# A change to a kernel

A Trainium2 kernel in raw Bass. Each change is traced through the code before it is run; then its result is given, and at the end why.

## The inputs

From the reference program:

~~~python
kernel_name = 'mk_gnn_preln_d2_gnn_r32_e38fb3'
~~~

The reference program's inputs, by name, type and shape:

~~~text
x: float32 [3125, 128]
src: int32 [103125]
dst: int32 [103125]
edge_type_8: int32 [103125]
L0_gnn_W_l1: float32 [128, 128]
L0_gnn_W_r1: float32 [128, 128]
L0_gnn_b1: float32 [128]
L0_gnn_W_l2: float32 [128, 128]
L0_gnn_W_r2: float32 [128, 128]
L0_gnn_b2: float32 [128]
L1_gnn_w1: float32 [8, 128, 128]
L1_gnn_sl1: float32 [128, 128]
L1_gnn_b1: float32 [128]
L1_gnn_w2: float32 [8, 128, 128]
L1_gnn_sl2: float32 [128, 128]
L1_gnn_b2: float32 [128]
~~~

## The kernel

This version passes the check below. Parts that the changes do not touch are left out, as marked.

~~~python
from contextlib import ExitStack
import concourse.bass as bass
from concourse import mybir
F32 = mybir.dt.float32
BF16 = mybir.dt.bfloat16
I32 = mybir.dt.int32
ALU = mybir.AluOpType
ACT = mybir.ActivationFunctionType
AX = mybir.AxisListType
P = 128
D = 128
NODES = 3125
NA, NB = 125, 25
EDGES = 103125
K = -(-EDGES // P)
TAIL = EDGES - (P - 1) * K
RELS = 8
GROUP = 31
SLOTS = 2
TURNS = K // (GROUP * SLOTS)
SUBS = [(0, 8), (8, 8), (16, 8), (24, 7)]
BLK = 5
BLKS = NB // BLK
HI, LO = 49, 64
CLASSES = NODES + 1
REC = 4
EMPTY_ROW = P * K
LN_EPS = 1e-5
NORM_EPS = 1e-12
CREDIT = SLOTS * GROUP
EDGE_CONSTS, CONSTS = 5, 14
N_WEIGHTS = 4 * 2 + 2 + 2
assert K == GROUP * SLOTS * TURNS and NA * NB == NODES and SUBS[-1][0] + SUBS[-1][1] == GROUP
class Steps:
    def __init__(self):
        self.base, self.here, self.i, self.per = 0, 0, None, 0
    def loop(self, i, per):
        self.base, self.here, self.i, self.per = self.base + self.here, 0, i, per
    def end_loop(self, turns):
        assert self.here == self.per, (self.here, self.per)
        self.base, self.here, self.i = self.base + turns * self.per, 0, None
    def next(self):
        self.here += 1
        return self.base + self.here if self.i is None else self.i * self.per + (self.base + self.here)
def build(nc, x, src, dst, edge_type_8, W_l1, W_r1, sb1, W_l2, W_r2, sb2, w1, sl1, rb1, w2, sl2, rb2, out):
    with ExitStack() as ctx:
        def sb(name, shape, dt=F32):
            return ctx.enter_context(nc.sbuf_tensor(name, shape, dt))
        def sem(name):
            return ctx.enter_context(nc.semaphore(name))
        def scratch(name, shape, dt=F32):
            return nc.dram_tensor(name, shape, dt).ap()
# ... lines 53 to 58 left out
        src_t = sb("src_t", [P, K], I32)
        dst_t = sb("dst_t", [P, K], I32)
        typ_t = sb("typ_t", [P, K], I32)
        prev_last = sb("prev_last", [P, 1], I32)
        dst_hi = sb("dst_hi", [P, K], I32)
        dst_lo = sb("dst_lo", [P, K], I32)
        rel_idx = sb("rel_idx", [P, K], I32)
        same = sb("same", [P, K])
        idx_ring = sb("idx_ring", [P, SLOTS, GROUP], I32)
        ring = sb("ring", [P, SLOTS, GROUP, D])
        spare = ring[:, 0, :, :].rearrange("p k d -> p (k d)")
# ... lines 70 to 74 left out
        ends = sb("ends", [NA, NB, D])
# ... lines 76 to 79 left out
        hit_w = sb("hit_w", [P, K * REC])
# ... lines 81 to 86 left out
        hot_hi = sb("hot_hi", [P, GROUP, HI], BF16)
        hot_lo = sb("hot_lo", [P, GROUP, LO], BF16)
# ... lines 89 to 91 left out
        ident = sb("ident", [P, P])
        ones = sb("ones", [P, P])
        upper = sb("upper", [HI, HI])
        hist = sb("hist", [HI, LO])
        cum = sb("cum", [HI, LO])
# ... lines 97 to 102 left out
        passes_last = sb("passes_last", [P, 1])
        passes_w = sb("passes_w", [P, P])
        passes_b = sb("passes_b", [P, P])
        scr1 = sb("scr1", [P, K])
        unsorted_p = sb("unsorted_p", [P, 2])
        unsorted_i = sb("unsorted_i", [1, 1], I32)
        carry_t = sb("carry_t", [P, P])
# ... lines 110 to 113 left out
        agg = sb("agg", [NA, BLK, D])
# ... lines 115 to 117 left out
        cen = sb("cen", [NA, BLK, D])
        h_t = sb("h_t", [NA, BLK, D])
        h_tr = sb("h_tr", [P, BLK, P])
        res = sb("res", [NA, BLK, D])
        st = sb("st", [NA, 4, BLK])
        eps_c = sb("eps_c", [NA, 1])
        xt_out = sb("xt_out", [NA, BLK, RELS * D])
        w_l = [None, sb("w_l1", [D, D]), sb("w_l2", [D, D])]
        w_self = [sb(f"w_self{t}", [D, D]) for t in range(4)]
        b_self = [sb(f"b_self{t}", [NA, D]) for t in range(4)]
        w_rel = [None, None, sb("w_rel2", [D, RELS, D]), sb("w_rel3", [D, RELS, D])]
        ps = ctx.enter_context(nc.psum_tensor("ps", [P, 8, 512], F32))
        flat = ps[:, :, :].rearrange("p b n -> p (b n)")
        ps_c = flat[:, 0:BLK * P].rearrange("p (j n) -> p j n", n=P)
        ps_t = flat[:, 1024:1024 + BLK * P].rearrange("p (j n) -> p j n", n=P)
        ps_o = flat[:, 2048:2048 + BLK * P].rearrange("p (j n) -> p j n", n=P)
        ps_xa, ps_xb = ps[:, 6, :], ps[:, 7, :]
        ps_hist = ps[0:HI, 6, 0:LO]
        ps_seen = flat[:, 0:CLASSES]
        ps_small = ps[:, 7, 0:8]
        edges_in = sem("edges_in")
# ... lines 139 to 157 left out
        records_in = sem("records_in")
        edges_sorted = sem("edges_sorted")
        idx_ready = sem("idx_ready")
        idx_staged = sem("idx_staged")
        group_begun = sem("group_begun")
        landed = [[sem(f"landed{s}{q}") for q in range(len(SUBS))] for s in range(SLOTS)]
        scan_done = sem("scan_done")
        stored = [sem(f"stored{s}") for s in range(SLOTS)]
        hot_ready = sem("hot_ready")
        hist_part = sem("hist_part")
        hist_added = sem("hist_added")
        base_ready = sem("base_ready")
        tot_ready = sem("tot_ready")
# ... lines 171 to 176 left out
        passes_bc = sem("passes_bc")
# ... lines 178 to 185 left out
        agg_ready = sem("agg_ready")
# ... lines 187 to 191 left out
        h_ready = sem("h_ready")
        h_t_full = sem("h_t_full")
        h_t_sb = sem("h_t_sb")
# ... lines 195 to 201 left out
        res_out = sem("res_out")
        def run_idx(l):
            return src_t if l < 2 else rel_idx
        def pipeline(eng, turn, steps=None, per=0):
            turn(0, None)
            with eng.Fori(0, BLKS - 1) as u:
                if steps:
                    steps.loop(u, per)
                turn(u + 1, u)
                if steps:
                    steps.end_loop(BLKS - 1)
            turn(None, BLKS - 1)
        def unsorted(eng):
            eng.wait_ge(check_int, 1)
            return eng.value_load(unsorted_i[:, :], min_val=0, max_val=P * K)
        block = ctx.enter_context(nc.Block())
        @block.sync
        def _(sp):
# ... lines 220 to 242 left out
            def store_runs(l, first=0, last=TURNS):
                rows = run_rows[l][0:P * K, :].rearrange("(p k) d -> p k d", k=K)
                with sp.Fori(first, last) as i:
                    for s in range(SLOTS):
                        for k0, kn in SUBS:
                            at = s * GROUP + k0
                            sp.wait_ge(scan_done, i * (SLOTS * GROUP) + (CREDIT + K * l + at + kn))
                            sp.dma_start(rows[:, bass.ds(i * (SLOTS * GROUP) + at, kn), :],
# ... lines 251 to 290 left out
                sp.wait_ge(table_out[t], 16 * BLKS + 1)
            sp.wait_ge(zero_out, 64)
            for s in range(SLOTS):
                sp.wait_ge(stored[s], 16 * len(SUBS) * TURNS * 4 + 1)
            for j in range(BLK):
                sp.wait_ge(xt_stored[j], 16 * BLKS * 2 + 1)
        @block.gpsimd
        def _(pool):
            made = Steps()
            def const(instruction):
                instruction.then_inc(consts_ready, 1)
                pool.wait_ge(consts_ready, made.next())
# ... lines 303 to 321 left out
                                     pattern=[[1, P]], channel_multiplier=-1))
            const(pool.affine_select(out=after_w[:, :], in_=ones[:, :], compare_op=ALU.is_ge, fill=0.0, base=0,
                                     pattern=[[-1, P]], channel_multiplier=1))
            assert made.here == CONSTS
            def gather_runs(l):
                with pool.Fori(0, TURNS) as i:
                    for s in range(SLOTS):
                        g = i * SLOTS + s
                        pool.wait_ge(idx_staged, g + (SLOTS * TURNS * l + 1))
                        pool.wait_ge(stored[s], i * (16 * len(SUBS)) + (16 * len(SUBS) * TURNS * l + 1))
                        pool.wait_ge(scan_done, g * GROUP + (CREDIT + K * l - GROUP + SUBS[0][1]))
                        pool.sem_inc(group_begun, 1)
                        for q, (k0, kn) in enumerate(SUBS):
                            for k in range(k0, k0 + kn):
                                pool.indirect_dma_start(
                                    out=ring[:, s, k, :], out_offset=None, in_=table[l],
                                    in_offset=bass.IndirectOffsetOnAxis(ap=idx_ring[:, s, k:k + 1], axis=0),
                                ).then_inc(landed[s][q], 16)
            def gather_ends(l):
                for s in range(SLOTS):
                    pool.wait_ge(stored[s], 16 * len(SUBS) * TURNS * (l + 1) + 1)
                if l == 0:
                    pool.wait_ge(zero_out, 64)
                    pool.wait_ge(idx_in, 16)
                else:
                    pool.wait_ge(agg_ready, BLKS * l + 1)
                for b in range(NB):
                    i, j = b // BLK, b % BLK
                    if i:
                        pool.wait_ge(end_row[j], 16 * (BLKS * l + i))
                    pool.indirect_dma_start(
                        out=ends[:, b, :], out_offset=None, in_=run_rows[l],
                        in_offset=bass.IndirectOffsetOnAxis(ap=end_idx[:, b:b + 1], axis=0),
                    ).then_inc(end_row[j], 16)
# ... lines 356 to 376 left out
        def _(act):
            def stage_idx(l):
                with act.Fori(0, TURNS) as i:
                    for s in range(SLOTS):
                        g = i * SLOTS + s
                        act.wait_ge(scan_done, g * GROUP + (K * l + CREDIT - GROUP))
                        act.copy(idx_ring[:, s, :], run_idx(l)[:, bass.ds(g * GROUP, GROUP)]).then_inc(idx_staged, 1)
            def blocks(t):
                per, base = {0: (1, 0), 1: (1, BLKS), 2: (2, 2 * BLKS)}.get(t, (0, 0))
                def copy_products(before, tiles):
                    for j in tiles:
                        m = before * BLK + (NB * (t - 2) + j)
                        act.wait_ge(xt_stored[j], before * 16 + (16 * BLKS * (t - 2) + 1))
                        for half, (full, copied) in enumerate(((xta_full, xta_sb), (xtb_full, xtb_sb))):
                            act.wait_ge(full, m + 1)
                            act.copy(xt_out[:, j, half * 512:half * 512 + 512],
                                     ps[0:NA, 6 + half, :]).then_inc(copied, 1)
                def root(k, r, layer_norm):
                    act.wait_ge(sq_ready, k * per + (base + r + 1))
                    if layer_norm:
                        act.activation(st[:, 2, :], st[:, 1, :], ACT.Sqrt, bias=eps_c[:, :],
                                       scale=1.0 / D).then_inc(root_ready, 1)
                    else:
                        act.activation(st[:, 2, :], st[:, 1, :], ACT.Sqrt).then_inc(root_ready, 1)
                def turn(k, before):
                    products = t >= 2 and before is not None
                    if products:
                        copy_products(before, (0,))
                    if k is not None and t in (1, 2):
                        act.wait_ge(agg_t_full, k + (BLKS * (t - 1) + 1))
                        act.copy(agg_t[:, :, 0:NA], ps_t[:, :, 0:NA]).then_inc(agg_t_sb, 1)
                    if products:
                        copy_products(before, (1, 2))
                    if k is not None and t in (0, 1, 2):
                        root(k, 0, t == 0)
                    if products:
                        copy_products(before, (3,))
                    if k is not None and t == 2:
                        root(k, 1, True)
                    if products:
                        copy_products(before, (4,))
                    if k is not None:
                        act.wait_ge(h_t_full, k + (BLKS * t + 2))
                        act.copy(h_tr[:, :, 0:NA], ps_t[:, :, 0:NA]).then_inc(h_t_sb, 1)
                pipeline(act, turn)
            act.wait_ge(consts_ready, CONSTS)
            blocks(0)
            with act.If(unsorted(act) != 0):
                act.wait_ge(edges_sorted, 1)
            act.wait_ge(edges_in, 16 * 7)
            stage_idx(0)
            blocks(1)
            stage_idx(1)
            blocks(2)
            act.wait_ge(idx_ready, 1)
            stage_idx(2)
            blocks(3)
            stage_idx(3)
        @block.tensor
        def _(pe):
            def count_before():
                chunks = [(c, min(512, CLASSES - c)) for c in range(0, CLASSES, 512)]
                def add(weights, start):
                    for c, width in chunks:
                        mm = pe.matmul(ps_seen[:, c:c + width], weights[:, :], hot[:, c:c + width],
                                       start=start, stop=True, skip_group_check=True)
                    return mm
                pe.wait_ge(sort_begun, 1)
                add(before_w, True).then_inc(seen_cleared, 1)
                with pe.Fori(0, K) as i:
                    pe.wait_ge(hot_made, i + 1)
                    add(before_w, False).then_inc(ranked, 1)
                    pe.wait_ge(rank_read, i + 1)
                    add(after_w, False).then_inc(counted, 1)
            def hist_groups():
                with pe.Fori(0, TURNS) as i:
                    for s in range(SLOTS):
                        g = i * SLOTS + s
                        pe.wait_ge(hot_ready, g * 2 + 2)
                        pe.wait_ge(hist_added, g + 1)
                        for k in range(GROUP):
                            mm = pe.matmul(ps_hist, hot_hi[:, k, :], hot_lo[:, k, :],
                                           start=(k == 0), stop=(k == GROUP - 1))
                        mm.then_inc(hist_part, 1)
                pe.wait_ge(tot_ready, 1)
                pe.matmul(ps_small[0:HI, 0:1], upper[:, :], cum[:, LO - 1:LO],
                          start=True, stop=True).then_inc(base_ready, 1)
            def carries(l):
                pe.wait_ge(last_copied, l + 1)
                pe.transpose(ps_t[:, 0, :], last_rows[:, :], ident[:, :]).then_inc(last_t, 1)
                pe.wait_ge(carry_scanned, l + 1)
                pe.transpose(ps_t[:, 1, :], carry_t[:, :], ident[:, :]).then_inc(carry_back, 1)
                pe.wait_ge(carry_split, l + 1)
# ... lines 470 to 527 left out
                count_before()
                pe.wait_ge(edges_sorted, 1)
            pe.wait_ge(passes_ready, 1)
            pe.matmul(ps_c[:, 0, :], passes_w[:, :], ident[:, :], start=True, stop=True).then_inc(passes_bc, 1)
            hist_groups()
            for t in range(1, 5):
                carries(t - 1)
                if t == 1:
                    pe.wait_ge(span_ready, 1)
                blocks(t)
        @block.vector
        def _(dve):
            v = Steps()
            def step(instruction):
                instruction.then_inc(vec, 1)
                dve.wait_ge(vec, v.next())
            def over(column):
                return column.unsqueeze(2).broadcast_to([NA, BLK, D])
            def blocks(t):
                op = ALU.max if t < 3 else ALU.add
                def turn(k, before):
                    roots = {0: (1, 0), 1: (1, BLKS), 2: (2, 2 * BLKS)}.get(t)
                    if k is not None:
                        tiles = bass.ds(k * BLK, BLK)
# ... lines 552 to 564 left out
                                          b_self[t][:, :].unsqueeze(1).broadcast_to([NA, BLK, D]),
                                          ALU.add).then_inc(self_sb, 1)
                        dve.wait_ge(self_sb, before + (BLKS * t + 2))
                    if k is None:
                        return
                    if t in (1, 2):
                        dve.wait_ge(prod_full, n)
                        step(dve.tensor_tensor(o_t[:, :, :], ps_o[0:NA, :, :], selfs, ALU.add))
                        step(dve.tensor_tensor(sq_t[:, :, :], o_t[:, :, :], o_t[:, :, :], ALU.mult))
                        dve.tensor_reduce(st[:, 1, :], sq_t[:, :, :], AX.X, ALU.add).then_inc(sq_ready, 1)
                        dve.wait_ge(root_ready, k * roots[0] + (roots[1] + 1))
                        step(dve.tensor_scalar(st[:, 3, :], st[:, 2, :], NORM_EPS, None, ALU.max))
# ... lines 577 to 611 left out
            def one_hots(g):
                dve.wait_ge(hist_part, g + 1)
                for hot, part, n in ((hot_hi, dst_hi, HI), (hot_lo, dst_lo, LO)):
                    dve.tensor_tensor(hot[:, :, :],
                                      part[:, bass.ds(g * GROUP, GROUP)].unsqueeze(2).broadcast_to([P, GROUP, n]),
                                      iota_f[:, 0:n].unsqueeze(1).broadcast_to([P, GROUP, n]),
                                      ALU.is_equal).then_inc(hot_ready, 1)
            def scan_group(l, i, s):
                g = i * SLOTS + s
                for q, (k0, kn) in enumerate(SUBS):
                    dve.wait_ge(landed[s][q], i * (16 * kn) + 16 * kn * (TURNS * l + 1))
                    for k in range(k0, k0 + kn):
                        before = ring[:, s, k - 1, :] if k else ring[:, 1 - s, GROUP - 1, :]
                        at = g * GROUP + k
                        dve.wait_ge(scan_done, at + (CREDIT + K * l))
                        dve.scalar_tensor_tensor(out=ring[:, s, k, :], in0=before,
                                                 scalar=same[:, bass.ds(at, 1)], in1=ring[:, s, k, :],
                                                 op0=ALU.mult, op1=ALU.max if l < 2 else ALU.add).then_inc(scan_done, 1)
            def scan_runs(l, first, last):
                with dve.Fori(first, last) as i:
                    for s in range(SLOTS):
                        scan_group(l, i, s)
            def keep_last(l):
                dve.wait_ge(scan_done, CREDIT + K * (l + 1))
                dve.tensor_copy(last_rows[:, :], ring[:, SLOTS - 1, GROUP - 1, :]).then_inc(last_copied, 1)
            def count_groups(g):
                for c in (g * 2, g * 2 + 1):
                    one_hots(c)
                    dve.wait_ge(hist_part, c + 2)
                    dve.tensor_tensor(hist[:, :], hist[:, :], ps_hist, ALU.add).then_inc(hist_added, 1)
                    dve.wait_ge(hist_added, c + 2)
            def scan_first_layer():
                half = TURNS // 2
                assert TURNS == 2 * half + 1 and SLOTS == 2
                with dve.Fori(0, half) as i:
                    for s in range(SLOTS):
                        count_groups(i * SLOTS + s)
                        scan_group(0, i, s)
                count_groups(half * SLOTS)
                node_bounds()
                scan_group(0, half, 0)
                scan_group(0, half, 1)
                spans()
                scan_runs(0, half + 1, TURNS)
            def node_bounds():
                step(dve.tensor_tensor_scan(cum[:, :], ones[0:HI, 0:LO], hist[:, :], 0.0, ALU.mult, ALU.add))
                dve.sem_inc(tot_ready, 1)
                dve.wait_ge(base_ready, 1)
                step(dve.tensor_copy(hist_base[:, :], ps_small[0:HI, 0:1]))
                step(dve.tensor_scalar(cum[:, :], cum[:, :], hist_base[:, :], -1.0, ALU.add, ALU.add))
                step(dve.scalar_tensor_tensor(out=hist_tmp[:, :], in0=cum[:, :], scalar=1.0, in1=hist[:, :],
                                              op0=ALU.add, op1=ALU.subtract))
                step(dve.tensor_scalar(hist_new[:, :], cum[:, :], -1.0, float(EMPTY_ROW), ALU.mult, ALU.add))
                step(dve.scalar_tensor_tensor(out=hist_new[:, :], in0=hist[:, :], scalar=0.0, in1=hist_new[:, :],
                                              op0=ALU.is_equal, op1=ALU.mult))
                dve.tensor_tensor(hist_idx[:, :], hist_new[:, :], cum[:, :], ALU.add).then_inc(bounds_ready, 1)
            def spans():
                dve.wait_ge(bounds_in, 32)
                step(dve.tensor_scalar(hit, end_b, hi_edge[:, :], None, ALU.is_lt))
                step(dve.scalar_tensor_tensor(out=hit, in0=end_b, scalar=lo_edge[:, :], in1=hit,
                                              op0=ALU.is_ge, op1=ALU.mult))
                dve.scalar_tensor_tensor(out=span[:, :, :].rearrange("p b a -> p a b"),
                                         in0=start_b.rearrange("p (a b) -> p a b", b=NB),
                                         scalar=lo_edge[:, :],
                                         in1=hit.rearrange("p (a b) -> p a b", b=NB),
                                         op0=ALU.is_lt, op1=ALU.mult).then_inc(span_ready, 1)
            def carries(l):
                dve.wait_ge(last_t, l + 1)
                dve.tensor_tensor_scan(carry_t[:, 1:P], passes_b[:, 0:P - 1], ps_t[:, 0, 0:P - 1], 0.0,
                                       ALU.mult, ALU.max if l < 2 else ALU.add).then_inc(carry_scanned, 1)
                dve.wait_ge(carry_back, l + 1)
                step(dve.tensor_copy(carry_parts[:, 0, :], ps_t[:, 1, :]))
                step(dve.tensor_tensor(carry[:, :], ps_t[:, 1, :], carry_parts[:, 0, :], ALU.subtract))
                step(dve.tensor_copy(carry_parts[:, 1, :], carry[:, :]))
                step(dve.tensor_tensor(carry_r[:, :], carry[:, :], carry_parts[:, 1, :], ALU.subtract))
                dve.tensor_copy(carry_parts[:, 2, :], carry_r[:, :]).then_inc(carry_split, 1)
# ... lines 688 to 729 left out
                         hist_added, counted, record_free, self_sb, *stored, *xt_stored):
                dve.sem_inc(free, 1)
            dve.sem_inc(scan_done, CREDIT)
            step(dve.memset(ring[:, SLOTS - 1, GROUP - 1, :], 0.0))
            step(dve.memset(hist[:, :], 0.0))
            step(dve.memset(carry_t[:, 0:1], 0.0))
            step(dve.memset(same[:, 0:1], 0.0))
            step(dve.memset(record[:, :], 0))
            blocks(0)
            dve.wait_ge(consts_ready, CONSTS)
            dve.wait_ge(edges_in, 16 * 7)
            step(dve.tensor_tensor(scr1[:, 0:K - 1], dst_t[:, 1:K], dst_t[:, 0:K - 1], ALU.is_lt))
            step(dve.tensor_reduce(unsorted_p[:, 0:1], scr1[:, 0:K - 1], AX.X, ALU.add))
            step(dve.tensor_tensor(unsorted_p[:, 1:2], dst_t[:, 0:1], prev_last[:, :], ALU.is_lt))
            dve.tensor_tensor(unsorted_p[:, 0:1], unsorted_p[:, 0:1], unsorted_p[:, 1:2], ALU.add).then_inc(unsorted_ready, 1)
            dve.wait_ge(check_sum, 1)
            dve.tensor_copy(unsorted_i[:, :], ps_small[0:1, 0:1]).then_inc(check_int, 1)
            with dve.If(unsorted(dve) != 0):
                sort_edges()
            step(dve.tensor_tensor(same[:, 1:K], dst_t[:, 1:K], dst_t[:, 0:K - 1], ALU.is_equal))
            step(dve.tensor_scalar(dst_hi[:, :], dst_t[:, :], 6, None, ALU.logical_shift_right))
            step(dve.tensor_scalar(dst_lo[:, :], dst_t[:, :], LO - 1, None, ALU.bitwise_and))
            dve.scalar_tensor_tensor(out=rel_idx[:, :], in0=src_t[:, :], scalar=float(RELS), in1=typ_t[:, :],
                                     op0=ALU.mult, op1=ALU.add).then_inc(idx_ready, 1)
            step(dve.tensor_tensor(passes[:, :], dst_t[:, 0:1], prev_last[:, :], ALU.is_equal))
            step(dve.tensor_copy(passes_last[:, :], dst_t[:, K - 1:K]))
            step(dve.scalar_tensor_tensor(out=passes[:, :], in0=dst_t[:, 0:1], scalar=passes_last[:, :],
                                          in1=passes[:, :], op0=ALU.is_equal, op1=ALU.mult))
            dve.tensor_scalar(passes_w[:, :], ones[:, :], passes[:, :], None, ALU.mult).then_inc(passes_ready, 1)
            dve.wait_ge(passes_bc, 1)
            step(dve.tensor_copy(passes_b[:, :], ps_c[:, 0, :]))
            for l in range(4):
                if l == 0:
                    scan_first_layer()
                else:
                    scan_runs(l, 0, TURNS)
                keep_last(l)
                carries(l)
                blocks(l + 1)
INPUTS = ["x", "src", "dst", "edge_type_8", "L0_gnn_W_l1", "L0_gnn_W_r1", "L0_gnn_b1", "L0_gnn_W_l2", "L0_gnn_W_r2",
          "L0_gnn_b2", "L1_gnn_w1", "L1_gnn_sl1", "L1_gnn_b1", "L1_gnn_w2", "L1_gnn_sl2", "L1_gnn_b2"]
def kernel(**inputs):
# ... lines 772 to 776 left out
    for name in INPUTS:
        a = np.ascontiguousarray(inputs[name])
        arrays[f"in_{name}"] = a
        args.append(nc.dram_tensor(f"in_{name}", a.shape, mybir.dt.from_np(a.dtype), kind="ExternalInput").ap())
    out = nc.dram_tensor("out", (NODES, D), F32, kind="ExternalOutput").ap()
# ... lines 782 to 784 left out
~~~

## The check

Each version is built for the chip and then run in the instruction-level simulator with its race detector on. The run must end, and the outputs must be finite and agree with the reference within bounds. A version can fail by a data race, a semaphore race, a deadlock, NaN or inf, wrong values, a read of memory that it has not written, or a refusal by the build. The simulator fills memory that was never written with NaN and refuses most reads of bytes that still belong to an earlier tile. The race detector takes semaphore waits and drains, with what follows from them, as order. Queue order serves between TensorE's matmuls and transposes, except in the row-tile case below; on another engine it does not order a compute instruction's write after an earlier compute instruction's read, whatever the distance. It also counts as data races, when nothing orders them, two engines on one PSUM bank and 32-partition quadrant, reads included; two matmuls from different row tiles of one tiling mode into one bank and quadrant; and two Pool instructions in which different Q7 cores both read or both write the same 16 partitions, the cores being counted from each operand's start partition. A wait on an engine's compute instruction covers its earlier compute instructions. Most reads of SBUF or PSUM bytes last written under another tensor's name are refused, padding included.

## Change 1, to the kernel above

~~~diff
--- before.py
+++ after.py
@@ -18,7 +18,13 @@
 GROUP = 31
 SLOTS = 2
 TURNS = K // (GROUP * SLOTS)
-SUBS = [(0, 8), (8, 8), (16, 8), (24, 7)]
+PE_STEPS = 6
+PE_FIRST = GROUP - PE_STEPS
+LANDS = {"max": [(0, 4), (4, 4), (8, 4), (12, 4), (16, 4), (20, 5)], "sum": [(0, 8), (8, 8), (16, 8), (24, 7)]}
+STORES = {"max": [(0, 8), (8, 8), (16, 9), (25, 6)], "sum": [(0, 8), (8, 8), (16, 8), (24, 7)]}
+KIND = ["max", "max", "sum", "sum"]
+GROUPS = K // GROUP
+HALF = TURNS // 2
 BLK = 5
 BLKS = NB // BLK
 HI, LO = 49, 64
@@ -28,9 +34,10 @@
 LN_EPS = 1e-5
 NORM_EPS = 1e-12
 CREDIT = SLOTS * GROUP
-EDGE_CONSTS, CONSTS = 5, 14
+N_STORES = 4
+EDGE_CONSTS, CONSTS = 5, 16
 N_WEIGHTS = 4 * 2 + 2 + 2
-assert K == GROUP * SLOTS * TURNS and NA * NB == NODES and SUBS[-1][0] + SUBS[-1][1] == GROUP
+assert K == GROUP * SLOTS * TURNS and NA * NB == NODES and GROUPS == TURNS * SLOTS and TURNS == 2 * HALF + 1
 class Steps:
     def __init__(self):
         self.base, self.here, self.i, self.per = 0, 0, None, 0
@@ -63,7 +70,7 @@
         dst_hi = sb("dst_hi", [P, K], I32)
         dst_lo = sb("dst_lo", [P, K], I32)
         rel_idx = sb("rel_idx", [P, K], I32)
-        same = sb("same", [P, K])
+        same = typ_t[:, :].bitcast(F32)
         idx_ring = sb("idx_ring", [P, SLOTS, GROUP], I32)
         ring = sb("ring", [P, SLOTS, GROUP, D])
         spare = ring[:, 0, :, :].rearrange("p k d -> p (k d)")
@@ -103,7 +110,6 @@
         passes_last = sb("passes_last", [P, 1])
         passes_w = sb("passes_w", [P, P])
         passes_b = sb("passes_b", [P, P])
-        scr1 = sb("scr1", [P, K])
         unsorted_p = sb("unsorted_p", [P, 2])
         unsorted_i = sb("unsorted_i", [1, 1], I32)
         carry_t = sb("carry_t", [P, P])
@@ -118,10 +124,18 @@
         cen = sb("cen", [NA, BLK, D])
         h_t = sb("h_t", [NA, BLK, D])
         h_tr = sb("h_tr", [P, BLK, P])
-        res = sb("res", [NA, BLK, D])
+        res = cen
         st = sb("st", [NA, 4, BLK])
+        xt_out = sb("xt_out", [NA, BLK, RELS * D])
+        h_parts = xt_out[:, :, :].rearrange("p j c -> p (j c)").bitcast(BF16)[:, 0:NB * 3 * D] \
+            .rearrange("p (b c d) -> p b c d", b=NB, c=3)
+        src_hot = ends[:, :, :].rearrange("p b d -> p (b d)").bitcast(BF16) \
+            .rearrange("p (o b e) -> p o b e", o=2, b=NB)
+        tile_no = sb("tile_no", [NA, NB, P], BF16)
+        lane_base = sb("lane_base", [NA, 1])
+        src_off = sb("src_off", [NA, PE_STEPS, P], BF16)
+        src_cols = sb("src_cols", [P, SLOTS, PE_STEPS])
         eps_c = sb("eps_c", [NA, 1])
-        xt_out = sb("xt_out", [NA, BLK, RELS * D])
         w_l = [None, sb("w_l1", [D, D]), sb("w_l2", [D, D])]
         w_self = [sb(f"w_self{t}", [D, D]) for t in range(4)]
         b_self = [sb(f"b_self{t}", [NA, D]) for t in range(4)]
@@ -132,6 +146,9 @@
         ps_t = flat[:, 1024:1024 + BLK * P].rearrange("p (j n) -> p j n", n=P)
         ps_o = flat[:, 2048:2048 + BLK * P].rearrange("p (j n) -> p j n", n=P)
         ps_xa, ps_xb = ps[:, 6, :], ps[:, 7, :]
+        ps_rows = flat[:, 0:SLOTS * PE_STEPS * P].rearrange("p (s m d) -> p s m d", s=SLOTS, m=PE_STEPS)
+        ps_src = flat[0:NA, 1536:1536 + PE_STEPS * P].rearrange("p (m e) -> p m e", m=PE_STEPS)
+        ps_passes = ps[:, 5, 0:P]
         ps_hist = ps[0:HI, 6, 0:LO]
         ps_seen = flat[:, 0:CLASSES]
         ps_small = ps[:, 7, 0:8]
@@ -158,9 +175,18 @@
         records_in = sem("records_in")
         edges_sorted = sem("edges_sorted")
         idx_ready = sem("idx_ready")
+        act_begun = sem("act_begun")
         idx_staged = sem("idx_staged")
         group_begun = sem("group_begun")
-        landed = [[sem(f"landed{s}{q}") for q in range(len(SUBS))] for s in range(SLOTS)]
+        landed = {kind: [[sem(f"landed_{kind}{s}{q}") for q in range(len(parts))] for s in range(SLOTS)]
+                  for kind, parts in LANDS.items()}
+        part0, part1, part2 = sem("part0"), sem("part1"), sem("part2")
+        rest_ready = sem("rest_ready")
+        src_staged = sem("src_staged")
+        src_spread = sem("src_spread")
+        off_ready = sem("off_ready")
+        src_hot_made = sem("src_hot_made")
+        rows_fetched = sem("rows_fetched")
         scan_done = sem("scan_done")
         stored = [sem(f"stored{s}") for s in range(SLOTS)]
         hot_ready = sem("hot_ready")
@@ -202,6 +228,8 @@
         res_out = sem("res_out")
         def run_idx(l):
             return src_t if l < 2 else rel_idx
+        def rest(t):
+            return (agg if t == 0 else cen)[:, :, :]
         def pipeline(eng, turn, steps=None, per=0):
             turn(0, None)
             with eng.Fori(0, BLKS - 1) as u:
@@ -244,7 +272,7 @@
                 rows = run_rows[l][0:P * K, :].rearrange("(p k) d -> p k d", k=K)
                 with sp.Fori(first, last) as i:
                     for s in range(SLOTS):
-                        for k0, kn in SUBS:
+                        for k0, kn in STORES[KIND[l]]:
                             at = s * GROUP + k0
                             sp.wait_ge(scan_done, i * (SLOTS * GROUP) + (CREDIT + K * l + at + kn))
                             sp.dma_start(rows[:, bass.ds(i * (SLOTS * GROUP) + at, kn), :],
@@ -291,7 +319,7 @@
                 sp.wait_ge(table_out[t], 16 * BLKS + 1)
             sp.wait_ge(zero_out, 64)
             for s in range(SLOTS):
-                sp.wait_ge(stored[s], 16 * len(SUBS) * TURNS * 4 + 1)
+                sp.wait_ge(stored[s], 16 * N_STORES * TURNS * 4 + 1)
             for j in range(BLK):
                 sp.wait_ge(xt_stored[j], 16 * BLKS * 2 + 1)
         @block.gpsimd
@@ -322,24 +350,28 @@
                                      pattern=[[1, P]], channel_multiplier=-1))
             const(pool.affine_select(out=after_w[:, :], in_=ones[:, :], compare_op=ALU.is_ge, fill=0.0, base=0,
                                      pattern=[[-1, P]], channel_multiplier=1))
+            const(pool.iota(tile_no[:, :, :], pattern=[[1, NB], [0, P]], base=0, channel_multiplier=0,
+                            allow_small_or_imprecise_dtypes=True))
+            const(pool.iota(lane_base[:, :], pattern=[[0, 1]], base=0, channel_multiplier=-NB,
+                            allow_small_or_imprecise_dtypes=True))
             assert made.here == CONSTS
             def gather_runs(l):
                 with pool.Fori(0, TURNS) as i:
                     for s in range(SLOTS):
                         g = i * SLOTS + s
                         pool.wait_ge(idx_staged, g + (SLOTS * TURNS * l + 1))
-                        pool.wait_ge(stored[s], i * (16 * len(SUBS)) + (16 * len(SUBS) * TURNS * l + 1))
-                        pool.wait_ge(scan_done, g * GROUP + (CREDIT + K * l - GROUP + SUBS[0][1]))
+                        pool.wait_ge(stored[s], i * (16 * N_STORES) + (16 * N_STORES * TURNS * l + 1))
+                        pool.wait_ge(scan_done, g * GROUP + (CREDIT + K * l - GROUP + 4))
                         pool.sem_inc(group_begun, 1)
-                        for q, (k0, kn) in enumerate(SUBS):
+                        for q, (k0, kn) in enumerate(LANDS[KIND[l]]):
                             for k in range(k0, k0 + kn):
                                 pool.indirect_dma_start(
                                     out=ring[:, s, k, :], out_offset=None, in_=table[l],
                                     in_offset=bass.IndirectOffsetOnAxis(ap=idx_ring[:, s, k:k + 1], axis=0),
-                                ).then_inc(landed[s][q], 16)
+                                ).then_inc(landed[KIND[l]][s][q], 16)
             def gather_ends(l):
                 for s in range(SLOTS):
-                    pool.wait_ge(stored[s], 16 * len(SUBS) * TURNS * (l + 1) + 1)
+                    pool.wait_ge(stored[s], 16 * N_STORES * TURNS * (l + 1) + 1)
                 if l == 0:
                     pool.wait_ge(zero_out, 64)
                     pool.wait_ge(idx_in, 16)
@@ -381,6 +413,17 @@
                         g = i * SLOTS + s
                         act.wait_ge(scan_done, g * GROUP + (K * l + CREDIT - GROUP))
                         act.copy(idx_ring[:, s, :], run_idx(l)[:, bass.ds(g * GROUP, GROUP)]).then_inc(idx_staged, 1)
+            def stage_src(l):
+                with act.Fori(0, TURNS) as i:
+                    for s in range(SLOTS):
+                        g = i * SLOTS + s
+                        act.wait_ge(scan_done, g * GROUP + (K * l + CREDIT - GROUP))
+                        act.copy(idx_ring[:, s, :], src_t[:, bass.ds(g * GROUP, GROUP)]).then_inc(idx_staged, 1)
+                        act.copy(src_cols[:, s, :],
+                                 src_t[:, bass.ds(g * GROUP + PE_FIRST, PE_STEPS)]).then_inc(src_staged, 1)
+                        act.wait_ge(src_spread, g + (GROUPS * l + 1))
+                        act.wait_ge(src_hot_made, g * PE_STEPS + (GROUPS * PE_STEPS * l + 1))
+                        act.activation(src_off[:, :, :], ps_src, ACT.Identity, bias=lane_base[:, :]).then_inc(off_ready, 1)
             def blocks(t):
                 per, base = {0: (1, 0), 1: (1, BLKS), 2: (2, 2 * BLKS)}.get(t, (0, 0))
                 def copy_products(before, tiles):
@@ -400,6 +443,10 @@
                         act.activation(st[:, 2, :], st[:, 1, :], ACT.Sqrt).then_inc(root_ready, 1)
                 def turn(k, before):
                     products = t >= 2 and before is not None
+                    if t < 2 and before is not None:
+                        act.wait_ge(rest_ready, before + (BLKS * t + 1))
+                        act.sem_inc(act_begun, 1)
+                        act.copy(h_parts[:, bass.ds(before * BLK, BLK), 1, :], rest(t)).then_inc(part1, 1)
                     if products:
                         copy_products(before, (0,))
                     if k is not None and t in (1, 2):
@@ -418,15 +465,19 @@
                     if k is not None:
                         act.wait_ge(h_t_full, k + (BLKS * t + 2))
                         act.copy(h_tr[:, :, 0:NA], ps_t[:, :, 0:NA]).then_inc(h_t_sb, 1)
+                        if t < 2:
+                            act.wait_ge(h_ready, k + (BLKS * t + 1))
+                            act.sem_inc(act_begun, 1)
+                            act.copy(h_parts[:, bass.ds(k * BLK, BLK), 0, :], h_t[:, :, :]).then_inc(part0, 1)
                 pipeline(act, turn)
             act.wait_ge(consts_ready, CONSTS)
             blocks(0)
             with act.If(unsorted(act) != 0):
                 act.wait_ge(edges_sorted, 1)
             act.wait_ge(edges_in, 16 * 7)
-            stage_idx(0)
+            stage_src(0)
             blocks(1)
-            stage_idx(1)
+            stage_src(1)
             blocks(2)
             act.wait_ge(idx_ready, 1)
             stage_idx(2)
@@ -448,19 +499,56 @@
                     add(before_w, False).then_inc(ranked, 1)
                     pe.wait_ge(rank_read, i + 1)
                     add(after_w, False).then_inc(counted, 1)
-            def hist_groups():
-                with pe.Fori(0, TURNS) as i:
+            def count_group(c):
+                pe.wait_ge(hot_ready, c * 2 + 2)
+                pe.wait_ge(hist_added, c + 1)
+                for k in range(GROUP):
+                    mm = pe.matmul(ps_hist, hot_hi[:, k, :], hot_lo[:, k, :],
+                                   start=(k == 0), stop=(k == GROUP - 1))
+                mm.then_inc(hist_part, 1)
+            def spread_sources(l, g, s):
+                pe.wait_ge(src_staged, g + (GROUPS * l + 1))
+                pe.wait_ge(off_ready, g + (GROUPS * l + 1))
+                for m in range(PE_STEPS):
+                    mm = pe.matmul(ps_src[:, m, :], src_cols[:, s, m:m + 1].broadcast_to([P, NA]), ident[:, :],
+                                   start=True, stop=True)
+                mm.then_inc(src_spread, 1)
+            def fetch_group(l, i, s, more, counts=False):
+                g = i * SLOTS + s
+                for m in range(PE_STEPS):
+                    if m == PE_STEPS - 1 and more:
+                        spread_sources(l, g + 1, 1 - s)
+                    n = g * PE_STEPS + (GROUPS * PE_STEPS * l + m)
+                    pe.wait_ge(src_hot_made, n + 2)
+                    pe.wait_ge(scan_done, g * GROUP + (K * l + CREDIT - SLOTS * GROUP + PE_FIRST + m + 1))
+                    for b in range(NB):
+                        for part in range(3):
+                            mm = pe.matmul(ps_rows[:, s, m, :], src_hot[:, m % 2, b, :], h_parts[:, b, part, :],
+                                           start=(b == 0 and part == 0), stop=(b == NB - 1 and part == 2))
+                    mm.then_inc(rows_fetched, 1)
+                    if counts and m == 2:
+                        count_group(g * 2)
+                    if counts and m == 4:
+                        count_group(g * 2 + 1)
+            def fetch(l):
+                pe.wait_ge(part2, BLKS * (l + 1))
+                pe.wait_ge(self_sb, BLKS * (l + 1) + 1)
+                pe.wait_ge(h_t_sb, BLKS * (l + 1))
+                spread_sources(l, 0, 0)
+                if l == 0:
+                    with pe.Fori(0, HALF) as i:
+                        for s in range(SLOTS):
+                            fetch_group(l, i, s, True, counts=True)
+                    fetch_group(l, HALF, 0, True, counts=True)
+                    pe.wait_ge(tot_ready, 1)
+                    pe.matmul(ps_small[0:HI, 0:1], upper[:, :], cum[:, LO - 1:LO],
+                              start=True, stop=True).then_inc(base_ready, 1)
+                    fetch_group(l, HALF, 1, True)
+                with pe.Fori(HALF + 1 if l == 0 else 0, TURNS - 1) as i:
                     for s in range(SLOTS):
-                        g = i * SLOTS + s
-                        pe.wait_ge(hot_ready, g * 2 + 2)
-                        pe.wait_ge(hist_added, g + 1)
-                        for k in range(GROUP):
-                            mm = pe.matmul(ps_hist, hot_hi[:, k, :], hot_lo[:, k, :],
-                                           start=(k == 0), stop=(k == GROUP - 1))
-                        mm.then_inc(hist_part, 1)
-                pe.wait_ge(tot_ready, 1)
-                pe.matmul(ps_small[0:HI, 0:1], upper[:, :], cum[:, LO - 1:LO],
-                          start=True, stop=True).then_inc(base_ready, 1)
+                        fetch_group(l, i, s, True)
+                for s in range(SLOTS):
+                    fetch_group(l, TURNS - 1, s, s < SLOTS - 1)
             def carries(l):
                 pe.wait_ge(last_copied, l + 1)
                 pe.transpose(ps_t[:, 0, :], last_rows[:, :], ident[:, :]).then_inc(last_t, 1)
@@ -528,13 +616,15 @@
                 count_before()
                 pe.wait_ge(edges_sorted, 1)
             pe.wait_ge(passes_ready, 1)
-            pe.matmul(ps_c[:, 0, :], passes_w[:, :], ident[:, :], start=True, stop=True).then_inc(passes_bc, 1)
-            hist_groups()
+            pe.matmul(ps_passes, passes_w[:, :], ident[:, :], start=True, stop=True).then_inc(passes_bc, 1)
+            fetch(0)
             for t in range(1, 5):
                 carries(t - 1)
                 if t == 1:
                     pe.wait_ge(span_ready, 1)
                 blocks(t)
+                if t == 1:
+                    fetch(1)
         @block.vector
         def _(dve):
             v = Steps()
@@ -545,6 +635,12 @@
                 return column.unsqueeze(2).broadcast_to([NA, BLK, D])
             def blocks(t):
                 op = ALU.max if t < 3 else ALU.add
+                def third_part(t, before):
+                    dve.wait_ge(part1, before + (BLKS * t + 1))
+                    parts = bass.ds(before * BLK, BLK)
+                    dve.tensor_tensor(h_parts[:, parts, 2, :], rest(t), h_parts[:, parts, 1, :],
+                                      ALU.subtract).then_inc(part2, 1)
+                    dve.wait_ge(part2, before + (BLKS * t + 1))
                 def turn(k, before):
                     roots = {0: (1, 0), 1: (1, BLKS), 2: (2, 2 * BLKS)}.get(t)
                     if k is not None:
@@ -565,11 +661,22 @@
                                           b_self[t][:, :].unsqueeze(1).broadcast_to([NA, BLK, D]),
                                           ALU.add).then_inc(self_sb, 1)
                         dve.wait_ge(self_sb, before + (BLKS * t + 2))
+                    if before is not None and t < 2:
+                        dve.wait_ge(part0, before + (BLKS * t + 1))
+                        dve.tensor_tensor(rest(t), h_t[:, :, :], h_parts[:, bass.ds(before * BLK, BLK), 0, :],
+                                          ALU.subtract).then_inc(rest_ready, 1)
+                        dve.wait_ge(rest_ready, before + (BLKS * t + 1))
+                    if before is not None and t == 0:
+                        third_part(t, before)
                     if k is None:
+                        if t == 1:
+                            third_part(t, before)
                         return
                     if t in (1, 2):
                         dve.wait_ge(prod_full, n)
                         step(dve.tensor_tensor(o_t[:, :, :], ps_o[0:NA, :, :], selfs, ALU.add))
+                        if t == 1 and before is not None:
+                            third_part(t, before)
                         step(dve.tensor_tensor(sq_t[:, :, :], o_t[:, :, :], o_t[:, :, :], ALU.mult))
                         dve.tensor_reduce(st[:, 1, :], sq_t[:, :, :], AX.X, ALU.add).then_inc(sq_ready, 1)
                         dve.wait_ge(root_ready, k * roots[0] + (roots[1] + 1))
@@ -616,43 +723,76 @@
                                       part[:, bass.ds(g * GROUP, GROUP)].unsqueeze(2).broadcast_to([P, GROUP, n]),
                                       iota_f[:, 0:n].unsqueeze(1).broadcast_to([P, GROUP, n]),
                                       ALU.is_equal).then_inc(hot_ready, 1)
-            def scan_group(l, i, s):
+            def scan_steps(l, g, s, k0, kn):
+                for k in range(k0, k0 + kn):
+                    before = ring[:, s, k - 1, :] if k else ring[:, 1 - s, GROUP - 1, :]
+                    row = ps_rows[:, s, k - PE_FIRST, :] if l < 2 and k >= PE_FIRST else ring[:, s, k, :]
+                    if l < 2 and k >= PE_FIRST:
+                        dve.wait_ge(rows_fetched, g * PE_STEPS + (GROUPS * PE_STEPS * l + k - PE_FIRST + 3))
+                    at = g * GROUP + k
+                    dve.wait_ge(scan_done, at + (CREDIT + K * l))
+                    dve.scalar_tensor_tensor(out=ring[:, s, k, :], in0=before, scalar=same[:, bass.ds(at, 1)],
+                                             in1=row, op0=ALU.mult,
+                                             op1=ALU.max if l < 2 else ALU.add).then_inc(scan_done, 1)
+            def scan_landed(l, i, s, q):
+                kind = KIND[l]
+                k0, kn = LANDS[kind][q]
+                dve.wait_ge(landed[kind][s][q], i * (16 * kn) + 16 * kn * (TURNS * (l % 2) + 1))
+                scan_steps(l, i * SLOTS + s, s, k0, kn)
+            def hot_sources(l, g, m):
+                n = g * PE_STEPS + (GROUPS * PE_STEPS * l + m)
+                dve.wait_ge(off_ready, g + (GROUPS * l + 2))
+                dve.wait_ge(rows_fetched, n + 1)
+                dve.tensor_tensor(src_hot[:, m % 2, :, :],
+                                  src_off[:, m, :].unsqueeze(1).broadcast_to([NA, NB, P]), tile_no[:, :, :],
+                                  ALU.is_equal).then_inc(src_hot_made, 1)
+            def add_histogram(c):
+                dve.wait_ge(hist_part, c + 2)
+                dve.tensor_tensor(hist[:, :], hist[:, :], ps_hist, ALU.add).then_inc(hist_added, 1)
+                dve.wait_ge(hist_added, c + 2)
+            def scan_max_group(l, i, s, more, counts=False):
                 g = i * SLOTS + s
-                for q, (k0, kn) in enumerate(SUBS):
-                    dve.wait_ge(landed[s][q], i * (16 * kn) + 16 * kn * (TURNS * l + 1))
-                    for k in range(k0, k0 + kn):
-                        before = ring[:, s, k - 1, :] if k else ring[:, 1 - s, GROUP - 1, :]
-                        at = g * GROUP + k
-                        dve.wait_ge(scan_done, at + (CREDIT + K * l))
-                        dve.scalar_tensor_tensor(out=ring[:, s, k, :], in0=before,
-                                                 scalar=same[:, bass.ds(at, 1)], in1=ring[:, s, k, :],
-                                                 op0=ALU.mult, op1=ALU.max if l < 2 else ALU.add).then_inc(scan_done, 1)
-            def scan_runs(l, first, last):
-                with dve.Fori(first, last) as i:
+                for q in range(len(LANDS["max"])):
+                    scan_landed(l, i, s, q)
+                    m = q + 2
+                    if m < PE_STEPS:
+                        hot_sources(l, g, m)
+                    elif more:
+                        hot_sources(l, g + 1, m - PE_STEPS)
+                    if counts and q == 0:
+                        one_hots(g * 2)
+                    if counts and q == 2:
+                        add_histogram(g * 2)
+                        one_hots(g * 2 + 1)
+                if counts:
+                    add_histogram(g * 2 + 1)
+                scan_steps(l, g, s, PE_FIRST, PE_STEPS)
+            def scan_max(l):
+                if l:
+                    dve.wait_ge(agg_ready, BLKS * l + 1)
+                hot_sources(l, 0, 0)
+                hot_sources(l, 0, 1)
+                if l == 0:
+                    with dve.Fori(0, HALF) as i:
+                        for s in range(SLOTS):
+                            scan_max_group(l, i, s, True, counts=True)
+                    scan_max_group(l, HALF, 0, True, counts=True)
+                    node_bounds()
+                    scan_max_group(l, HALF, 1, True)
+                    spans()
+                with dve.Fori(HALF + 1 if l == 0 else 0, TURNS - 1) as i:
                     for s in range(SLOTS):
-                        scan_group(l, i, s)
+                        scan_max_group(l, i, s, True)
+                for s in range(SLOTS):
+                    scan_max_group(l, TURNS - 1, s, s < SLOTS - 1)
+            def scan_sum(l):
+                with dve.Fori(0, TURNS) as i:
+                    for s in range(SLOTS):
+                        for q in range(len(LANDS["sum"])):
+                            scan_landed(l, i, s, q)
             def keep_last(l):
                 dve.wait_ge(scan_done, CREDIT + K * (l + 1))
                 dve.tensor_copy(last_rows[:, :], ring[:, SLOTS - 1, GROUP - 1, :]).then_inc(last_copied, 1)
-            def count_groups(g):
-                for c in (g * 2, g * 2 + 1):
-                    one_hots(c)
-                    dve.wait_ge(hist_part, c + 2)
-                    dve.tensor_tensor(hist[:, :], hist[:, :], ps_hist, ALU.add).then_inc(hist_added, 1)
-                    dve.wait_ge(hist_added, c + 2)
-            def scan_first_layer():
-                half = TURNS // 2
-                assert TURNS == 2 * half + 1 and SLOTS == 2
-                with dve.Fori(0, half) as i:
-                    for s in range(SLOTS):
-                        count_groups(i * SLOTS + s)
-                        scan_group(0, i, s)
-                count_groups(half * SLOTS)
-                node_bounds()
-                scan_group(0, half, 0)
-                scan_group(0, half, 1)
-                spans()
-                scan_runs(0, half + 1, TURNS)
             def node_bounds():
                 step(dve.tensor_tensor_scan(cum[:, :], ones[0:HI, 0:LO], hist[:, :], 0.0, ALU.mult, ALU.add))
                 dve.sem_inc(tot_ready, 1)
@@ -730,39 +870,43 @@
                          hist_added, counted, record_free, self_sb, *stored, *xt_stored):
                 dve.sem_inc(free, 1)
             dve.sem_inc(scan_done, CREDIT)
+            dve.sem_inc(off_ready, 1)
+            dve.sem_inc(src_hot_made, 1)
+            dve.sem_inc(rows_fetched, 2)
             step(dve.memset(ring[:, SLOTS - 1, GROUP - 1, :], 0.0))
             step(dve.memset(hist[:, :], 0.0))
             step(dve.memset(carry_t[:, 0:1], 0.0))
-            step(dve.memset(same[:, 0:1], 0.0))
             step(dve.memset(record[:, :], 0))
             blocks(0)
             dve.wait_ge(consts_ready, CONSTS)
             dve.wait_ge(edges_in, 16 * 7)
-            step(dve.tensor_tensor(scr1[:, 0:K - 1], dst_t[:, 1:K], dst_t[:, 0:K - 1], ALU.is_lt))
-            step(dve.tensor_reduce(unsorted_p[:, 0:1], scr1[:, 0:K - 1], AX.X, ALU.add))
+            step(dve.tensor_tensor(hit_w[:, 0:K - 1], dst_t[:, 1:K], dst_t[:, 0:K - 1], ALU.is_lt))
+            step(dve.tensor_reduce(unsorted_p[:, 0:1], hit_w[:, 0:K - 1], AX.X, ALU.add))
             step(dve.tensor_tensor(unsorted_p[:, 1:2], dst_t[:, 0:1], prev_last[:, :], ALU.is_lt))
             dve.tensor_tensor(unsorted_p[:, 0:1], unsorted_p[:, 0:1], unsorted_p[:, 1:2], ALU.add).then_inc(unsorted_ready, 1)
             dve.wait_ge(check_sum, 1)
             dve.tensor_copy(unsorted_i[:, :], ps_small[0:1, 0:1]).then_inc(check_int, 1)
             with dve.If(unsorted(dve) != 0):
                 sort_edges()
+            dve.scalar_tensor_tensor(out=rel_idx[:, :], in0=src_t[:, :], scalar=float(RELS), in1=typ_t[:, :],
+                                     op0=ALU.mult, op1=ALU.add).then_inc(idx_ready, 1)
+            dve.wait_ge(idx_ready, 1)
+            step(dve.memset(same[:, 0:1], 0.0))
             step(dve.tensor_tensor(same[:, 1:K], dst_t[:, 1:K], dst_t[:, 0:K - 1], ALU.is_equal))
             step(dve.tensor_scalar(dst_hi[:, :], dst_t[:, :], 6, None, ALU.logical_shift_right))
             step(dve.tensor_scalar(dst_lo[:, :], dst_t[:, :], LO - 1, None, ALU.bitwise_and))
-            dve.scalar_tensor_tensor(out=rel_idx[:, :], in0=src_t[:, :], scalar=float(RELS), in1=typ_t[:, :],
-                                     op0=ALU.mult, op1=ALU.add).then_inc(idx_ready, 1)
             step(dve.tensor_tensor(passes[:, :], dst_t[:, 0:1], prev_last[:, :], ALU.is_equal))
             step(dve.tensor_copy(passes_last[:, :], dst_t[:, K - 1:K]))
             step(dve.scalar_tensor_tensor(out=passes[:, :], in0=dst_t[:, 0:1], scalar=passes_last[:, :],
                                           in1=passes[:, :], op0=ALU.is_equal, op1=ALU.mult))
             dve.tensor_scalar(passes_w[:, :], ones[:, :], passes[:, :], None, ALU.mult).then_inc(passes_ready, 1)
             dve.wait_ge(passes_bc, 1)
-            step(dve.tensor_copy(passes_b[:, :], ps_c[:, 0, :]))
+            step(dve.tensor_copy(passes_b[:, :], ps_passes))
             for l in range(4):
-                if l == 0:
-                    scan_first_layer()
+                if l < 2:
+                    scan_max(l)
                 else:
-                    scan_runs(l, 0, TURNS)
+                    scan_sum(l)
                 keep_last(l)
                 carries(l)
                 blocks(l + 1)
~~~

### Trace

1. The hunks in order.
 - Constants: `PE_STEPS = 6`, `PE_FIRST = 25`, `LANDS`, `STORES`, `KIND`, `GROUPS`, `HALF`. `CONSTS` goes to 16.
 - SBUF: `same` becomes a view of `typ_t`, `scr1` goes, `res = cen`. `h_parts` lies over `xt_out` and `src_hot` over `ends`. `tile_no`, `lane_base`, `src_off` and `src_cols` are new.
 - PSUM: `ps_rows` (flat 0 up), `ps_src` (flat 1536 up), `ps_passes` (bank 5).
 - Semaphores: `landed` by kind, `part0/1/2`, `rest_ready`, `src_staged`, `src_spread`, `off_ready`, `src_hot_made`, `rows_fetched`, `act_begun`.
 - Sync: store splits and the final count. Pool: two iotas, gathers of k 0..24 only in max layers.
 - Act: `stage_src`, and two bf16 parts. PE: `spread_sources`, `fetch_group`, `fetch`, with counting moved inside.
 - Vector: `third_part`, `hot_sources`, `scan_max`, `scan_sum`, preloads, and a new order of `rel_idx` and `same`.

2. Sizes. K = ceil(103125/128) = 806, 31·2·13 = 806, GROUPS = 26, HALF = 6. New bytes per partition are 6400 + 4 + 1536 + 48 = 7988. Removed are 3224 + 3224 + 2560 = 9008, so space shrinks. `h_parts` needs 25·3·128·2 = 19200 bytes of 20480. `src_hot` needs 2·25·128·2 = 12800, exactly `ends`. Both keep the name of the tensor underneath.

3. Does `same` over `typ_t` destroy types too early? `rel_idx` reads `typ_t`, then `dve.wait_ge(idx_ready, 1)` precedes `memset(same[:, 0:1])`. That line closes it.

4. Landing counts. In a max layer each q adds 16·kn per turn. The wait `i * (16 * kn) + 16 * kn * (TURNS * (l % 2) + 1)` gives 64 at l=0, i=0, q=0 and 64·14 at l=1, i=0. Layers 2 and 3 use the separate "sum" set with the same arithmetic. `STORES` has four pieces in both kinds, matching `N_STORES = 4`. The max pieces 8+8+9+6 = 31 cover the group.

5. Are ring rows 25..30, no longer gathered, still protected from a store in progress? The vector engine writes them after `landed` of that group, whose gathers follow Pool's wait on `stored[s]`. The wait chain covers all pieces of the previous use.

6. Handshake for sources, group 0. Preloads are `off_ready` 1, `src_hot_made` 1, `rows_fetched` 2. PE waits `src_staged` 1 and `off_ready` 1, then raises `src_spread` to 1. Act waits that and `src_hot_made` 1, writes `src_off`, and `off_ready` becomes 2. `hot_sources(0,0,0)` waits `off_ready` 2 and `rows_fetched` 1, and `hot_sources(0,0,1)` waits 2. `src_hot_made` reaches 3. PE m=0 waits 2, m=1 waits 3.

7. Could group g and g+1 wait on each other? PE spreads g+1 before its m=5 matmuls. That needs `src_staged` of g+1, for which Act needs scan steps through group g-1. Hot (g,5) comes at q=3. Hot (g+1,0) at q=4 needs `off_ready` g+3, raised by Act after `src_spread` g+2 counts and after six hots of group g, all available. Count group 2g after m=2 needs `one_hots(2g)`, issued at q=0; count 2g+1 after m=4 needs `one_hots` at q=2. At g=12 counts 24 and 25 finish the 26, then `tot_ready` and `base_ready` meet in order. At g=25 `more` is false on both engines. No cycle.

8. Source arithmetic. `src_off` is src − 25·lane, compared with b, so exactly one (lane, b) matches node 25·lane+b. A bf16 rounding of large offsets cannot fall into 0..24, where integers are exact. Three bf16 parts recover h closely. The dependence on how the tables are arranged sits partly in left-out lines of blocks.

9. PSUM layout of `ps_rows`: `flat[:, 0:SLOTS * PE_STEPS * P]` viewed as s, m, d. Slot stride is 6·128 = 768 fp32, while a bank holds 512. Slot 0: m=0..3 at 0..511 (bank 0), m=4,5 at 512..767 (bank 1). Slot 1: m=0,1 at 768..1023 (bank 1), m=2..5 at 1024..1535 (bank 2). Bank 1 belongs to both slots.
 `ps_src` at 1536..2303 is banks 3 and 4, written by PE and read by Act in turn, via `src_spread` and `off_ready`.

10. Can PE write slot 1, m=0 while the vector engine reads slot 0, m=4? Take l=0, g=0, s=0. The vector order is q=4: `hot_sources(0, 1, 0)`; q=5: `hot_sources(0, 1, 1)`, n=7, waiting `rows_fetched` 8, so all six rows of group 0 are fetched. Then `add_histogram(1)`, then `scan_steps(l, g, s, PE_FIRST, PE_STEPS)`, reading slot 0 m=0..5.
 PE for g=1, m=0 has n=6. It waits `src_hot_made` 8: preload 1 plus seven hots (0..6), where the seventh is the q=4 one, before the scan steps. It also waits `scan_done` ≥ 31 + 62 − 62 + 26 = 57, below even the preload of 62.

11. Does any other wait order them? The vector read at k=29 waits `rows_fetched` ≥ 0 + 29 − 25 + 3 = 7, so only five rows of group 0. The PE write for group 1 is not covered, and step 10's waits do not reach the read. `add_histogram(1)` waits on a PE count issued after m=4 of group 0, also before. PE's own `spread_sources` for group 1 waits `off_ready` 2 and `src_staged` 2, whose Act wait is `scan_done` ≥ 31 + 62 − 31 = 62, i.e. zero steps. Nothing joins PE's write of (1,0) or (1,1) to the reads of (0,4) and (0,5).

12. A middle even group, g=14: PE m=0 of g=15 waits `scan_done` 15·31 + 26 = 491, or 429 steps; the read of (14,4) is step 14·31 + 29 = 463, later. The same gap is present. The odd group is clean: vector reads banks 1 and 2 while PE writes m=0,1 of slot 0 in bank 0, and m=2 of the next group waits for a hot made after those reads.

13. Both accesses cover all four quadrants of bank 1, with different columns. The Trainium skill's PSUM page says a collision goes by bank and quadrant, not by address, and that a TensorE write with a VectorE read raises it. The check counts it as a data race.

14. Other items. PE and vector share banks 6 and 7 only in turn, as in the old `hist_part`/`hist_added` exchange. Act's reads of `ps_src` touch no bank of `ps_rows`. The broadcast fp32 stationary operand and the iota into bf16 with the permission flag show no rule broken; the Trainium skill does not say that a zero step is refused there.

15. Weighing: waits and counts balance, space shrinks, values look sound. The bank 1 sharing between slot 0 m=4,5 reads and slot 1 m=0,1 writes has no order on any schedule and occurs from the first group. The forecast is a data race by PSUM bank conflict.

Verdict before the run: it fails with a data race (chance of passing: 6 in 100).

### Result

The version failed with a data race.

~~~text
PsumBankConflict: PSUM bank conflict (core 0): DVE READ(ps) and the earlier PE WRITE(ps) both use PSUM bank 1, partitions 0-31, and nothing orders them: the earlier instruction is PE instruction #696 and engine DVE is only synchronized with PE instructions through #576.
Prior Instruction I-3328 :  PE Matmult out=[dt.float32@ps_set+896:[[4096, 128], [1, 128]]] in=[dt.bfloat16@xt_out_set+5632:[[10240, 125], [1, 128]], dt.bfloat16@ends_set+4992:[[6400, 125], [1, 128]]] start_tensor_calc=False stop_tensor_calc=False tile_size=(128, 128) tile_position=(0, 0) 
Current Instruction I-9986 : DVE TensorScalarPtr out=[dt.float32@ring_set+3712:[[7936, 128], [1, 128]]] in=[dt.float32@ring_set+3584:[[7936, 128], [1, 128]], dt.float32@typ_t_set:R[DVE_tmp_9991][[806, 128], [1, 1]], dt.float32@ps_set+512:[[4096, 128], [1, 128]]] op0=AluOpType.mult reverse0=False op1=AluOpType.max reverse1=False apply_transpose=False is_tensor_scalar_addr=False is_scalar_tensor_tensor=True is_tensor_tensor_scan=False negate_second_output=False  update:S[scan_done]++1
~~~

## Trying a fix

Steps 9 to 11 found it: the PE write at `ps_set+896` is slot 1, m=1; the DVE read at `ps_set+512` is slot 0, m=4. Slots need separate banks. The same slip: at group 25, `more` is false, so row reads can meet later same-bank writes; wait for six.

~~~diff
--- before.py
+++ after.py
@@ -147,7 +147,7 @@
         ps_o = flat[:, 2048:2048 + BLK * P].rearrange("p (j n) -> p j n", n=P)
         ps_xa, ps_xb = ps[:, 6, :], ps[:, 7, :]
-        ps_rows = flat[:, 0:SLOTS * PE_STEPS * P].rearrange("p (s m d) -> p s m d", s=SLOTS, m=PE_STEPS)
-        ps_src = flat[0:NA, 1536:1536 + PE_STEPS * P].rearrange("p (m e) -> p m e", m=PE_STEPS)
-        ps_passes = ps[:, 5, 0:P]
+        ps_rows = flat[:, 0:SLOTS * 1024].rearrange("p (s m d) -> p s m d", s=SLOTS, m=8)
+        ps_src = flat[0:NA, 2048:2048 + PE_STEPS * P].rearrange("p (m e) -> p m e", m=PE_STEPS)
+        ps_passes = ps_c[:, 0, :]
         ps_hist = ps[0:HI, 6, 0:LO]
         ps_seen = flat[:, 0:CLASSES]
@@ -729,5 +729,5 @@
                     row = ps_rows[:, s, k - PE_FIRST, :] if l < 2 and k >= PE_FIRST else ring[:, s, k, :]
                     if l < 2 and k >= PE_FIRST:
-                        dve.wait_ge(rows_fetched, g * PE_STEPS + (GROUPS * PE_STEPS * l + k - PE_FIRST + 3))
+                        dve.wait_ge(rows_fetched, g * PE_STEPS + (GROUPS * PE_STEPS * l + PE_STEPS + 2))
                     at = g * GROUP + k
                     dve.wait_ge(scan_done, at + (CREDIT + K * l))
~~~

Slots take banks 0-1 and 2-3, and `ps_src` takes 4-5. `ps_passes` returns to bank 0, whose first row write waits for a hot made after the copy to `passes_b`. A slot's next writes wait for a hot made after its reads. The six-row wait closes group 25 without a cycle, since all six hots precede the scan. `fetch` waits for the block readers of reused banks. Left-out block lines, with `res = cen`, could hide another fault. Chance of passing: 77 in 100.

The patched version passed the check.

The run confirms the bank split with the six-row wait in the simulator; the patched version was not run on a chip, and neither hunk was tested alone. This cures the fault. The wait adds order only in group 25 of each max layer, giving up overlap of reads of m=0..3, bank 2, with writes of m=4,5, bank 3. That `fetch` waits for all block readers rests partly on left-out lines.

## Why change 1 failed

The deciding rule is one bank and quadrant, whatever the columns; it is in the check and the Trainium skill's PSUM page. That page measures a TensorE write against a VectorE access as a hardware error with wrong reads, so overlap on a chip would do harm (not run). Before the change every scanned row came from `ring` in SBUF, so these scan reads touched no PSUM bank.

The trace in hindsight. The forecast was right, and by the message's own pair; steps 9 to 11 decided it.

One step is false in part. Step 12 says "The odd group is clean". Group 25 has `more` false, so at l=0 its last hot, m=5, waits `rows_fetched` 156, four rows of that group after the preload of 2. The read of m=2 waits 155. PE may still write m=4 or m=5 in bank 2 while DVE reads m=2 there. With the slots split, m=4 and m=5 still share bank 3, and the six-row wait orders them (not run alone).

The result does not settle steps 7 and 8 by itself. The patched version keeps the source arithmetic and the handshake apart from the longer row wait, and its pass supports them in the simulator; step 8 leaned on left-out lines.

To carry over. When rows of a PSUM ring share a bank of 512 fp32 columns, list the bank and the quadrants of every row. Require an order between each access by another engine and every matmul into the same bank and quadrant, including in the last group, where prefetch waits drop out.
